# Multi-head cross-attention with output projection, residual and layer normalisation

A Trainium2 kernel in raw Bass, and a series of changes to it. Each change is traced through the code, then its result is given.

The kernel runs 16 batches of 256 queries against 77 keys with 16 heads of width 16, and each engine walks the same numbered steps so that several batches are in flight at once. TensorE forms projections, block-diagonal score tiles, scores for the maxima and weighted values in PSUM; ScalarE rounds high parts and takes exponentials; VectorE takes remainders, maxima and the normalisation; GpSimd takes further remainders and finishes the rows; SP issues most DMAs. Queries are kept as rounded copies `q_low` and `q_high` and a remainder `q_lo`, two slots of two batches each, and 32 rows of each rounded copy are overwritten with the row maxima that shift the scores. Keys sit in four slots of `kblk`, and setup buffers are overlaid later by `result`, `y`, `p32` and others. Ordering comes from explicit semaphores, with thresholds computed from the step number by `S.wait`.

## The inputs

The reference program's inputs, by name, type and shape:

~~~text
x: float32 [16, 256, 256]
ctx_1024: float32 [16, 77, 256]
L0_xattn_W_qkv: float32 [768, 256]
L0_xattn_b_qkv: float32 [768]
L0_xattn_W_o: float32 [256, 256]
L0_xattn_b_o: float32 [256]
L0_xattn_ln_gamma: float32 [256]
L0_xattn_ln_beta: float32 [256]
~~~

## The kernel

This version passes the check below. Parts that the changes do not touch are left out, as marked.

~~~python
import math
from contextlib import ExitStack
import concourse.bass as bass
from concourse import mybir
F32 = mybir.dt.float32
F32R = mybir.dt.float32r
BF16 = mybir.dt.bfloat16
FP16 = mybir.dt.float16
U32 = mybir.dt.uint32
ALU = mybir.AluOpType
ACT = mybir.ActivationFunctionType
AX = mybir.AxisListType
B, SQ, D, SKV, H = 16, 256, 256, 77, 16
DK = D // H
P = 128
HALVES = 2
HH = H // HALVES
KC = D // P
QT = SQ // P
PAIR = 2 * SQ
PACKED = HH * SKV
TILES = -(-PACKED // P)
WIDE = TILES * P
UNITS = HALVES * TILES // 2
DMAX_HEADS = HH // 2
DMAX = QT * HALVES * 2
VW = DK + 1
VP = 3
GROUP = 4
GROUPS = B // GROUP
GK = GROUP * SKV
KSLOTS = 4
PSLOTS = 4
P32SLOTS = 2
MROWS = 32
LOW_TILES = 3
MIX_LOW = SKV * HH // 2 // P * P
MIX_HIGH = -(-SKV * HH // 2 // P) * P
LN_EPS = 1e-5
SCALE = 1.0 / math.sqrt(DK)
EXP_SHIFT = 10 * math.log(2.0)
LAST_STEP = B + 2
def segments():
    out = []
    for t in range(TILES):
        for h in range(HH):
            a, b = max(P * t, SKV * h), min(P * (t + 1), SKV * (h + 1))
            if a < b:
                out.append((t, h, a - P * t, a - SKV * h, b - a, len(out)))
    return out
SEGMENTS = segments()
NSEG = len(SEGMENTS)
class Step:
    def __init__(self, first):
        self.first = s = first
        self.scores = 0 <= s < B
        self.maxima = -1 <= s < B - 1
        self.output = 0 <= s - 1 < B
        self.norm = 0 <= s - 2 < B
        self.store = 0 <= s - 3 < B
        self.project_q = s % 2 == 0 and 0 <= s <= B - 4
        self.load_x = s % 2 == 0 and 0 <= s <= B - 6
        self.split_x = s % 2 == 1 and 1 <= s <= B - 5
        self.load_k = s % 2 == 0 and 2 <= s <= B - 4
    def lin(self, a, c, by=1):
        return (a * self.first + c) // by
    def wait(self, eng, sem, a, c, by=1):
        if self.lin(a, c, by) > 0:
            eng.wait_ge(sem, self.lin(a, c, by))
    def batch(self, tensor, back, axis):
        return tensor[self.first - back] if axis == 0 else tensor[:, self.first - back]
def all_steps(emit):
    for s in range(LAST_STEP + 1):
        emit(Step(s))
def cross_attention_kernel(nc, xT, x, cT, wqT, wkT, wvT, woT, bias_cols, bias_rows, ident,
                           minus_low, minus_high, out):
    ctx = ExitStack()
    with ctx:
        def sb(name, shape, dt, stack=ctx):
            return stack.enter_context(nc.sbuf_tensor(name, shape, dt))
        def sem(name):
            return ctx.enter_context(nc.semaphore(name))
# ... lines 83 to 105 left out
        early = ExitStack()
        vparts = sb("vparts", [SKV, B, H, VP, VW], BF16, early)
        w_raw = sb("w_raw", [P, 4, KC, D], F32, early)
        wk_h, wk_l = sb("wk_h", [P, KC, D], F32R, early), sb("wk_l", [P, KC, D], F32R, early)
        wv_h, wv_l = sb("wv_h", [P, KC, D], F32R, early), sb("wv_l", [P, KC, D], F32R, early)
        c_raw = sb("c_raw", [P, 2, KC, GK], F32, early)
        c_h, c_l = sb("c_h", [P, 2, KC, GK], F32R, early), sb("c_l", [P, 2, KC, GK], F32R, early)
        vrest = sb("vrest", [SKV, 2, 2, D], F32, early)
        early.close()
        q_mix = [sb("q_mix0", [P, HALVES, 2, PAIR], F32R)]
        result = sb("result", [P, 2, QT, D], F32)
        y = sb("y", [P, QT, D], F32)
        used = 4 * (HALVES * 2 * PAIR + 2 * QT * D + QT * D)
        sb("unused", [P, (2 * B * H * VP * VW - used) // 4], F32)
        p32 = sb("p32", [P, P32SLOTS, 2, SQ], F32)
        p_h, p_l = sb("p_h", [P, PSLOTS, 2, SQ], FP16), sb("p_l", [P, PSLOTS, 2, SQ], FP16)
        ctx_n = sb("ctx_n", [P, QT, D], F32)
        ctx_h, ctx_l = sb("ctx_h", [P, HALVES, SQ], F32R), sb("ctx_l", [P, HALVES, SQ], F32R)
        x_rows = sb("x_rows", [P, 2, QT, D], F32)
        q_mix.append(sb("q_mix1", [P, HALVES, 2, PAIR], F32R))
        def bank(name, shape):
            return ctx.enter_context(nc.psum_tensor(name, shape, F32))
        ps_s = [bank(f"ps_s{n}", [P, 2, SQ]) for n in range(2)]
        ps_acc = [bank(f"ps_acc{n}", [P, 512]) for n in range(2)]
        ps_d = [bank(f"ps_d{n}", [P, 512]) for n in range(2)]
        ps_x = [bank(f"ps_x{n}", [P, 512]) for n in range(2)]
        ld_w = [sem(f"ld_w{n}") for n in range(4)]
        ld_c = [sem(f"ld_c{n}") for n in range(2)]
        ld_cols, ld_rows, ld_ident, ld_minus = sem("ld_cols"), sem("ld_rows"), sem("ld_ident"), sem("ld_minus")
        ld_xT = sem("ld_xT")
        ld_k = [sem(f"ld_k{n}") for n in range(2)]
        ld_twin = [sem(f"ld_twin{n}") for n in range(2)]
        ld_mix = [sem(f"ld_mix{n}") for n in range(2)]
        ld_v = [sem(f"ld_v{n}") for n in range(2)]
        ld_x = [sem(f"ld_x{n}") for n in range(2)]
        st_out = [sem(f"st_out{n}") for n in range(2)]
        st_last = sem("st_last")
        cleared_k = [sem(f"cleared_k{n}") for n in range(2)]
        cleared_v, cleared_parts, cleared_m = sem("cleared_v"), sem("cleared_parts"), sem("cleared_m")
        minus_set, minus_copied, shift_set = sem("minus_set"), sem("minus_copied"), sem("shift_set")
        w_hi, w_lo = sem("w_hi"), sem("w_lo")
        c_hi, c_lo = sem("c_hi"), sem("c_lo")
        bo_done = sem("bo_done")
        pe_bo, pe_k, pe_v = sem("pe_bo"), sem("pe_k"), sem("pe_v")
        k_hi, k_lo = sem("k_hi"), sem("k_lo")
# ... lines 151 to 160 left out
        centred, scaled, result_done, finished = sem("centred"), sem("scaled"), sem("result_done"), sem("finished")
        block = ctx.enter_context(nc.Block())
        xT_v = xT.rearrange("(k p) q -> p k q", p=P)
        cT_v = cT.rearrange("(k p) q -> p k q", p=P)
        x_v = x.rearrange("(b t p) d -> b p t d", p=P, t=QT)
        out_v = out.rearrange("(b t p) d -> b p t d", p=P, t=QT)
        WK, WV, WQ, WO = range(4)
        split_w = {WK: (wk_h, wk_l), WV: (wv_h, wv_l), WQ: (wq_h, wq_l), WO: (wo_h, wo_l)}
        V_TASKS = B // 2
        def merged(t):
            return (t + 1) * P <= MIX_LOW or t * P >= MIX_HIGH
        def context_turned(s, f):
            return (ps_d[0], 0) if s == B and f else (ps_x[0], f * SQ)
        low_rows, high_rows = slice(P - MROWS, P), slice(0, MROWS)
        low_cols, high_cols = LOW_TILES * P, PACKED - LOW_TILES * P
        v_batch = HALVES * NSEG * VP * VW
        stage = vblk_all[:, (B - 2) * v_batch:].bitcast(F32)
        stage_low = stage[low_rows, 0:HALVES * low_cols].rearrange("p (f c) -> p f c", f=HALVES)
        stage_high = stage[high_rows, 0:HALVES * high_cols].rearrange("p (f c) -> p f c", f=HALVES)
        @block.sync
        def _(sp):
            def load_weight(n, w):
                sp.dma_start(w_raw[:, n], w.rearrange("(k p) n -> p k n", p=P)).then_inc(ld_w[n], 16)
            def load_k(batch, slot):
                for h in range(HH):
                    rows = slice(DK * h, DK * (h + 1))
                    sp.dma_start(
                        kblk[rows, 2 * slot:2 * slot + 2, :, :, SKV * h:SKV * (h + 1)].rearrange("p b f l k -> p (b f l) k").bitcast(F32),
                        kT[rows, bass.ds(batch, 2)].rearrange("p b f l k -> p (b f l) k").bitcast(F32)).then_inc(ld_k[slot], 16)
            def load_twins(batch, slot):
                for h in range(HH):
                    rows, twin = slice(DK * h, DK * (h + 1)), slice((DK * h + P // 2) % P, (DK * h + P // 2) % P + DK)
                    k0, k1 = SKV * h, SKV * (h + 1)
                    k0, k1 = (k0, min(k1, MIX_LOW)) if h < HH // 2 else (max(k0, MIX_HIGH), k1)
                    sp.dma_start(kblk[twin, 2 * slot:2 * slot + 2, :, 0, k0:k1].rearrange("p b f k -> p (b f) k").bitcast(F32),
                                 kT[rows, bass.ds(batch, 2), :, 0, k0 - SKV * h:k1 - SKV * h]
                                 .rearrange("p b f k -> p (b f) k").bitcast(F32),
                                 allow_slow_non_contiguous=k1 - k0 == 1).then_inc(ld_twin[slot], 16)
            def load_mix(slot):
                low, high = slice(0, P // 2), slice(P // 2, P)
                for part, to, source, rows in ((0, low, q_low, low), (0, high, q_lo, low),
                                               (1, low, q_lo, high), (1, high, q_high, high)):
                    sp.dma_start(q_mix[slot][to, :, part].bitcast(F32), source[slot][rows].bitcast(F32)).then_inc(ld_mix[slot], 16)
            def load_v(part):
                sp.wait_ge(cleared_v, (1, 3)[part])
                for done in (v_hi, v_mid, v_low):
                    sp.wait_ge(done, V_TASKS // 2 * (part + 1))
                b0, b1 = HALVES * B // 2 * part, HALVES * B // 2 * (part + 1)
                src = vparts[:].rearrange("p b (f h) v w -> p (b f) h (v w)", h=HH)
                dst = vblk.rearrange("p b f n v w -> p (b f) n (v w)")
                for t, h, row, key, n, seg in SEGMENTS:
                    sp.dma_start(dst[row:row + n, b0:b1, seg], src[key:key + n, b0:b1, h]).then_inc(ld_v[part], 16)
            load_weight(WK, wkT)
            load_weight(WV, wvT)
            load_weight(WQ, wqT)
            sp.dma_start(xT_raw[:], xT_v[:, :, 0:PAIR]).then_inc(ld_xT, 16)
            sp.dma_start(stage_low, minus_low).then_inc(ld_minus, 16)
            sp.dma_start(stage_high, minus_high).then_inc(ld_minus, 16)
# ... lines 219 to 225 left out
            sp.wait_ge(x_lo, 1)
            sp.dma_start(xT_raw[:], xT_v[:, :, PAIR:2 * PAIR]).then_inc(ld_xT, 16)
            sp.wait_ge(cleared_k[1], 2)
            sp.wait_ge(minus_set, 2)
            for slot in range(1, KSLOTS):
                for rows, c0, c1 in ((low_rows, 0, low_cols), (high_rows, low_cols, PACKED)):
                    sp.dma_start(kblk[rows, slot, :, 1, c0:c1].bitcast(F32),
                                 kblk[rows, 0, :, 1, c0:c1].bitcast(F32)).then_inc(minus_copied, 16)
            load_k(2, 1)
            load_v(0)
            def step(S):
                s = S.first
                if S.load_x:
                    S.wait(sp, x_lo, 1, 4, by=2)
                    sp.dma_start(xT_raw[:], xT_v[:, :, bass.ds(S.lin(SQ, 4 * SQ), PAIR)]).then_inc(ld_xT, 16)
                if S.load_k:
                    if s == 2:
                        sp.wait_ge(k_lo, HALVES * GROUPS)
                    S.wait(sp, pe_s, UNITS, 0)
                    load_k(S.lin(1, 2), (s // 2 + 1) % 2)
                    load_twins(S.lin(1, 2), (s // 2 + 1) % 2)
                if S.scores:
                    if s == 0:
                        sp.wait_ge(pe_v, V_TASKS)
                        sp.wait_ge(pe_bo, 1)
                    S.wait(sp, y_done, 1, -1)
                    sp.dma_start(x_rows[:, s % 2], S.batch(x_v, 0, 0)).then_inc(ld_x[s % 2], 16)
                if s == 0:
                    load_twins(2, 1)
                if s == 1:
                    load_v(1)
                if S.store:
                    if s < LAST_STEP:
                        S.wait(sp, result_done, 1, -2)
                        sp.dma_start(S.batch(out_v, 3, 0), result[:, (s - 3) % 2]).then_inc(st_out[(s - 3) % 2], 16)
                    else:
                        for t in range(QT):
                            sp.wait_ge(finished, t + 1)
                            sp.dma_start(out_v[B - 1][:, t], result[:, (B - 1) % 2, t]).then_inc(st_last, 16)
                if S.project_q:
                    S.wait(sp, q_lo_done, 1, 4)
                    if s == 2:
                        sp.wait_ge(ld_v[1], 16 * NSEG)
                    load_mix((s // 2 + 1) % 2)
            all_steps(step)
            sp.wait_ge(st_out[0], 16 * B // 2)
            sp.wait_ge(st_out[1], 16 * (B // 2 - 1))
            sp.wait_ge(st_last, 16 * QT)
        @block.tensor
        def _(pe):
            def mm(o, w, m, start, stop):
                return nc.tensor.matmul(o, w, m, start=start, stop=stop, skip_group_check=True)
            def three(o, w, m):
                for k in range(KC):
                    ins = chunk(o, w, m, k, k == 0)
                return ins
            def chunk(o, w, m, k, start):
                for a, b in ((0, 0), (0, 1), (1, 0)):
                    ins = mm(o, w(a, k), m(b, k), start and (a, b) == (0, 0), k == KC - 1 and (a, b) == (1, 0))
                return ins
            def project_k(g):
                if g:
                    pe.wait_ge(c_lo, g + 1)
                for f in range(HALVES):
# ... lines 290 to 303 left out
                    if g == 2:
                        pe.wait_ge(q_lo_done, f + 1)
                    elif g:
                        pe.wait_ge(k_lo, HALVES * (g - 1) + f + 1)
                    three(ps_x[f][:, 0:GK], lambda a, k: (wk_h, wk_l)[a][:, k, f * P:(f + 1) * P],
                          lambda b, k: (c_h, c_l)[b][:, g % 2, k, :]).then_inc(pe_k, 1)
            def project_v(g, n):
                if g:
                    pe.wait_ge(v_rest1, 2 * g + n - 1)
                for j in range(2):
                    at = (2 * n + j) * SKV
                    ins = three(ps_acc[n][0:SKV, j * D:(j + 1) * D],
                                lambda a, k: (c_h, c_l)[a][:, g % 2, k, at:at + SKV],
                                lambda b, k: (wv_h, wv_l)[b][:, k, :])
                ins.then_inc(pe_v, 1)
            def project_q(f):
                three(ps_x[f][:], lambda a, k: (wq_h, wq_l)[a][:, k, f * P:(f + 1) * P],
                      lambda b, k: (xT_h, xT_l)[b][:, k, :]).then_inc(pe_q, 1)
# ... lines 322 to 329 left out
            for f in range(HALVES):
                pe.wait_ge(k_lo, HALVES + f + 1)
                project_q(f)
            def step(S, between={}):
                s = S.first
                nb = s + 1
                def max_bank(j):
                    return ps_d[((DMAX + 1) * nb + j) % 2]
                def max_scores(j):
                    t, f, n = j // 4, j // 2 % 2, j % 2
                    rows = slice(n * P // 2, (n + 1) * P // 2)
                    if j == 0:
                        if nb % 2 == 0:
                            S.wait(pe, ld_k[nb // 2 % 2], 16 * HH, 16 * HH * (5 - nb % 4), by=4)
                            S.wait(pe, q_hi, 1, 3)
                        S.wait(pe, max_done, DMAX, DMAX)
                    elif j == 1:
                        S.wait(pe, m_done, 1, 1)
                    else:
                        S.wait(pe, max_done, DMAX, DMAX + j - 1)
                    q0 = nb % 2 * SQ + t * P
                    mm(max_bank(j)[:, 0:DMAX_HEADS * SKV], q_low[nb // 2 % 2][rows, f, q0:q0 + P],
                       kblk[rows, nb % KSLOTS, f, 0, n * DMAX_HEADS * SKV:(n + 1) * DMAX_HEADS * SKV],
                       True, True).then_inc(pe_d, 1)
                def turn_maxima():
                    S.wait(pe, max_done, DMAX, 2 * DMAX)
                    for t in range(QT):
                        ins = nc.tensor.transpose(max_bank(DMAX)[0:MROWS, t * P:(t + 1) * P], maxima[:, t, :], ident_sb[:])
                    ins.then_inc(pe_m, 1)
                def score_tile(u, n):
                    f, t = divmod(2 * u + n, TILES)
                    if n == 0:
                        S.wait(pe, exp16, UNITS, u - 1)
                        if s == 0 and u == 1:
                            pe.wait_ge(bo_done, 1)
                    if u == 0 and n == 0:
                        S.wait(pe, m_done, 1, 1)
                        S.wait(pe, q_lo_done, 1, 2 - s % 2)
                        if s == 0:
                            pe.wait_ge(minus_copied, 2 * (KSLOTS - 1) * 16)
                        elif s % 2 == 0:
                            S.wait(pe, ld_twin[s // 2 % 2], 16 * HH, 16 * HH * (s % 4), by=4)
                            S.wait(pe, ld_mix[s // 2 % 2], 16 * 4, 16 * 4 * (s % 4), by=4)
                    tile = slice(t * P, (t + 1) * P)
                    cols = slice(s % 2 * SQ, (s % 2 + 1) * SQ)
                    slot = s // 2 % 2
                    q = (q_low if t < LOW_TILES else q_high)[slot][:, f, cols]
                    o = ps_s[(UNITS * s + u) % 2][:, n, :]
                    if s >= 2 and merged(t):
                        mm(o, kblk[:, s % KSLOTS, f, 0, tile], q_mix[slot][:, f, t >= LOW_TILES, cols], True, False)
                    else:
                        mm(o, kblk[:, s % KSLOTS, f, 0, tile], q, True, False)
                        mm(o, kblk[:, s % KSLOTS, f, 0, tile], q_lo[slot][:, f, cols], False, False)
                    ins = mm(o, kblk[:, s % KSLOTS, f, 1, tile], q, False, True)
                    if n == 1:
                        ins.then_inc(pe_s, 1)
                def weigh(u, n, back):
                    g = 2 * u + n
                    f, t = divmod(g, TILES)
                    slot = (UNITS * (s - back) + u) % PSLOTS
                    heads = [x[1] for x in SEGMENTS if x[0] == t]
                    s0 = [x[5] for x in SEGMENTS if x[0] == t][0]
# ... lines 392 to 395 left out
                    if g == 0:
                        if s == B // 2:
                            pe.wait_ge(ld_v[1], 16 * NSEG)
                        if s == 0:
                            pe.wait_ge(ld_v[0], 16 * NSEG)
                            pe.wait_ge(v_rest1, V_TASKS)
                    for qt in range(QT):
# ... lines 403 to 410 left out
                def turn_context(*halves):
                    S.wait(pe, norm_done, HALVES, halves[-1] - 1)
                    if S.project_q:
                        S.wait(pe, q_lo_done, 1, 3)
                    else:
                        S.wait(pe, ctx_lo, 1, -1)
                    for f in halves:
                        bank, at = context_turned(s, f)
                        for qt in range(QT):
                            ins = nc.tensor.transpose(bank[:, at + qt * P:at + (qt + 1) * P],
                                                      ctx_n[:, qt, f * P:(f + 1) * P], ident_sb[:])
                    ins.then_inc(pe_t, 1)
                def project_out(*halves):
                    S.wait(pe, ctx_lo, 1, halves[-1] if s == B else 0)
                    if S.project_q:
                        S.wait(pe, q_lo_done, 1, 4)
                    else:
                        S.wait(pe, y_done, 1, -1)
# ... lines 429 to 438 left out
                def next_q(f):
                    if s == 0:
                        pe.wait_ge(k_lo, HALVES * (GROUPS - 1) + f + 1)
                    if f == 0:
                        S.wait(pe, x_lo, 1, 4, by=2)
                        S.wait(pe, ctx_lo, 1, -1)
                    else:
                        S.wait(pe, y_done, 1, -1)
                    project_q(f)
# ... lines 448 to 475 left out
            def project_bias():
                for k in range(KC):
                    ins = mm(ps_s[1][:, 0, :], bv_sb[:, k:k + 1].to_broadcast([P, P]), w_raw[:, WO, k, :], k == 0, k == KC - 1)
                ins.then_inc(pe_bo, 1)
# ... lines 480 to 484 left out
            def bias_and_key():
                project_bias()
                project_k(2)
# ... lines 488 to 493 left out
        def _(act):
            copy, add = ACT.Copy, ACT.Identity
            weights = list(split_w.items())
            def load_context(g):
                act.dma_start(c_raw[:, g % 2], cT_v[:, :, g * GK:(g + 1) * GK]).then_inc(ld_c[g % 2], 16)
# ... lines 499 to 503 left out
            def weight_hi(n):
                w, (hi, _) = weights[n]
                act.wait_ge(ld_w[w], 16)
                nc.scalar.activation(hi[:], w_raw[:, w], copy).then_inc(w_hi, 1)
            def context_hi(g):
                act.wait_ge(ld_c[g % 2], 16 * (g // 2 + 1))
                if g >= 2:
                    act.wait_ge(pe_v, 2 * (g - 1))
                nc.scalar.activation(c_h[:, g % 2], c_raw[:, g % 2], copy).then_inc(c_hi, 1)
            def key_hi(g):
                for f in range(HALVES):
                    act.wait_ge(pe_k, HALVES * g + f + 1)
                    nc.scalar.activation(kT[:, GROUP * g:GROUP * (g + 1), f, 0, :],
                                         ps_x[f][:, 0:GK].rearrange("p (b k) -> p b k", k=SKV), add,
                                         bias=bk_sb[:, f:f + 1]).then_inc(k_hi, 1)
            def value_part(v, part):
                return vparts[:, 2 * v:2 * v + 2, :, part, 0:DK].rearrange("p b h w -> p (b h) w")
            def value_hi(v):
                act.wait_ge(pe_v, v + 1)
                nc.scalar.activation(value_part(v, 0), ps_acc[v % 2][0:SKV, :].rearrange("p (n w) -> p n w", w=DK),
                                     copy).then_inc(v_hi, 1)
            def value_mid(v):
                act.wait_ge(v_rest1, v + 1)
                nc.scalar.activation(value_part(v, 1), vrest[:, v % 2].rearrange("p b (h w) -> p (b h) w", w=DK),
                                     copy).then_inc(v_mid, 1)
            def query_hi(f, slot):
                nc.scalar.activation(q_low[slot][:, f], ps_x[f][:], add, bias=bq_sb[:, f:f + 1])
                nc.scalar.activation(q_high[slot][:, f], ps_x[f][:], add, bias=bq_sb[:, f:f + 1]).then_inc(q_hi, 1)
            def split_x():
                nc.scalar.activation(xT_h[:], xT_raw[:], copy).then_inc(x_hi, 1)
            weight_hi(0)
            context_hi(0)
            weight_hi(1)
            act.wait_ge(ld_cols, 16)
            key_hi(0)
            context_hi(1)
            act.wait_ge(c_lo, 1)
# ... lines 541 to 544 left out
            split_x()
            value_hi(1)
            key_hi(1)
            value_mid(0)
            value_mid(1)
            value_hi(2)
            context_hi(2)
            for f in range(HALVES):
                act.wait_ge(pe_q, f + 1)
                query_hi(f, 0)
            def step(S):
                s = S.first
                def exponentials(u):
                    S.wait(act, pe_s, UNITS, u + 1)
                    S.wait(act, rest16, UNITS, u + 1 - P32SLOTS)
                    S.wait(act, pe_e, UNITS, u + 1 - PSLOTS)
                    if s == 0 and u == 0:
                        act.wait_ge(pe_bo, 1)
                        act.wait_ge(w_lo, 4)
                    n = UNITS * s + u
                    nc.scalar.activation(p32[:, n % P32SLOTS], ps_s[n % 2][:], ACT.Exp, scale=SCALE)
                    nc.scalar.activation(p_h[:, n % PSLOTS], ps_s[n % 2][:], ACT.Exp, scale=SCALE).then_inc(exp16, 1)
                def context_hi_part(*halves):
                    f, n = halves[0], len(halves)
                    S.wait(act, pe_t, 1, f if s == B else 0)
                    S.wait(act, pe_o, 1, -1)
                    bank, at = context_turned(s, f)
                    nc.scalar.activation(ctx_h[:, f:f + n], bank[:, at:at + n * SQ].rearrange("p (f q) -> p f q", q=SQ),
                                         copy).then_inc(ctx_hi, 1)
                def write_maxima():
                    S.wait(act, pe_m, 1, 2)
                    if s == -1:
                        act.wait_ge(shift_set, 1)
                    nb = s + 1
                    cols = slice(nb % 2 * SQ, (nb % 2 + 1) * SQ)
                    m = ps_d[((DMAX + 1) * nb + DMAX) % 2][0:MROWS, 0:SQ].unsqueeze(1).broadcast_to([MROWS, HALVES, SQ])
                    nc.scalar.activation(q_low[nb // 2 % 2][low_rows, :, cols], m, add, bias=shift[low_rows, 0:1])
                    nc.scalar.activation(q_high[nb // 2 % 2][high_rows, :, cols], m, add,
                                         bias=shift[high_rows, 0:1]).then_inc(m_done, 1)
                for u in range(UNITS):
                    if u == 4 and S.maxima:
                        write_maxima()
                    if u == 3 and S.output and s < B and S.project_q:
                        context_hi_part(0, 1)
                    if S.scores:
                        exponentials(u)
                    if s == 0 and u < 2:
                        value_mid(V_TASKS - 2 + u)
                    if u < HALVES and S.project_q:
                        S.wait(act, pe_q, 1, 3 + u)
                        S.wait(act, pe_s, UNITS, 0)
                        query_hi(u, (s // 2 + 1) % 2)
                    if u == (2 if S.project_q else 1) and S.store and s < LAST_STEP:
                        S.wait(act, root_done, 1, -2)
                        S.wait(act, centred, QT, -2 * QT)
                        for t in range(QT):
                            r = result[:, (s - 3) % 2, t]
                            nc.scalar.activation(r, r, copy, scale=rs_y[:, (s - 3) % 2, t:t + 1]).then_inc(scaled, 1)
                    if s == B and u == 0:
                        context_hi_part(0)
                        context_hi_part(1)
                    if u == 3 and S.output and s < B and not S.project_q:
                        context_hi_part(0, 1)
                    if u == 3 and S.split_x:
                        S.wait(act, ld_xT, 8, 8 * 5)
                        S.wait(act, pe_q, 1, 3)
                        split_x()
# ... lines 612 to 632 left out
        def _(dve):
            weights = list(split_w.items())
            v_ = nc.vector
            def lo(out_, whole, hi):
                return v_.tensor_tensor(out_, whole, hi.bitcast(F32), ALU.subtract)
            def lo_biased(out_, whole, bias, hi):
                return v_.scalar_tensor_tensor(out_, whole, bias, hi.bitcast(F32), ALU.add, ALU.subtract)
            v_.memset(shift[:], -EXP_SHIFT / SCALE).then_inc(shift_set, 1)
            v_.memset(kblk[:, 0].bitcast(F32), 0.0).then_inc(cleared_k[0], 1)
            v_.memset(maxima[:], 0.0).then_inc(cleared_m, 1)
            def weight_lo(n):
                w, (hi, low) = weights[n]
                dve.wait_ge(w_hi, n + 1)
                lo(low[:], w_raw[:, w], hi[:]).then_inc(w_lo, 1)
            def context_lo(g):
                dve.wait_ge(c_hi, g + 1)
                lo(c_l[:, g % 2], c_raw[:, g % 2], c_h[:, g % 2]).then_inc(c_lo, 1)
            def key_lo(g):
                for f in range(HALVES):
                    dve.wait_ge(k_hi, HALVES * g + f + 1)
                    part = kT[:, GROUP * g:GROUP * (g + 1), f]
                    lo_biased(part[:, :, 1, :], ps_x[f][:, 0:GK].rearrange("p (b k) -> p b k", k=SKV),
                              bk_sb[:, f:f + 1], part[:, :, 0, :]).then_inc(k_lo, 1)
            def value_part(v, part):
                return vparts[:, 2 * v:2 * v + 2, :, part, 0:DK].rearrange("p b h w -> p (b h) w")
            def value_rest(v):
                dve.wait_ge(v_hi, v + 1)
                if v >= 2:
                    dve.wait_ge(v_low, v - 1)
                v_.tensor_tensor(vrest[:, v % 2].rearrange("p b (h w) -> p (b h) w", w=DK),
                                 ps_acc[v % 2][0:SKV, :].rearrange("p (n w) -> p n w", w=DK),
                                 value_part(v, 0), ALU.subtract).then_inc(v_rest1, 1)
            def query_lo(f, slot):
                lo_biased(q_lo[slot][:, f], ps_x[f][:], bq_sb[:, f:f + 1], q_high[slot][:, f]).then_inc(q_lo_done, 1)
            def split_x():
                lo(xT_l[:], xT_raw[:], xT_h[:]).then_inc(x_lo, 1)
            def set_minus():
                dve.wait_ge(cleared_k[0], 1)
                dve.wait_ge(ld_minus, 32)
                v_.tensor_copy(kblk[low_rows, 0, :, 1, 0:low_cols], stage_low).then_inc(minus_set, 1)
                v_.tensor_copy(kblk[high_rows, 0, :, 1, low_cols:PACKED], stage_high).then_inc(minus_set, 1)
            weight_lo(0)
            context_lo(0)
# ... lines 676 to 688 left out
            for f in range(HALVES):
                dve.wait_ge(q_hi, f + 1)
                query_lo(f, 0)
            def step(S, between={}):
# ... lines 693 to 697 left out
                def accumulated(f):
                    return ps_acc[f][:, 0:QT * HH * VW].rearrange("p (t h w) -> p t h w", t=QT, w=VW)
                def max_of(j):
                    t, f, n = j // 4, j // 2 % 2, j % 2
                    S.wait(dve, pe_d, DMAX, DMAX + j + 1)
                    if j == 0:
                        S.wait(dve, pe_m, 1, 1)
                    h0 = f * HH + n * DMAX_HEADS
                    v_.tensor_reduce(maxima[:, t, h0:h0 + DMAX_HEADS],
                                     ps_d[((DMAX + 1) * (s + 1) + j) % 2][:, 0:DMAX_HEADS * SKV]
                                     .rearrange("p (h k) -> p h k", k=SKV), AX.X, ALU.max).then_inc(max_done, 1)
                    if j in between:
                        between[j]()
                def denominators(f):
                    S.wait(dve, pe_e, UNITS, 0 if f else UNITS // 2 + 1 - UNITS)
                    v_.reciprocal(recip[:, f], accumulated(f)[:, :, :, DK]).then_inc(rec_done, 1)
                def normalize(f):
                    S.wait(dve, rec_done, HALVES, f + 1 - HALVES)
                    if f == 0:
                        S.wait(dve, pe_t, 1, -1)
                    v_.tensor_tensor(ctx_n[:, :, f * P:(f + 1) * P].rearrange("p t (h w) -> p t h w", w=DK),
                                     accumulated(f)[:, :, :, 0:DK],
                                     recip[:, f].unsqueeze(3).broadcast_to([P, QT, HH, DK]),
                                     ALU.mult).then_inc(norm_done, 1)
                def bias_x():
                    slot = (s - 1) % 2
                    S.wait(dve, ld_x[slot], 8, 8 - 8 * slot)
                    v_.tensor_tensor(x_rows[:, slot], x_rows[:, slot], bo_sb.unsqueeze(1).broadcast_to([P, QT, D]),
                                     ALU.add).then_inc(x_biased, 1)
                def residual():
                    if s == 2:
                        dve.wait_ge(ld_v[1], 16 * NSEG)
                    S.wait(dve, pe_o, 1, -1)
                    S.wait(dve, x_biased, 1, -1)
                    if not last:
                        S.wait(dve, centred, QT, -2 * QT)
                    v_.tensor_tensor(y_s.rearrange("p t d -> p (t d)"), ps_x[1][:],
                                     x_rows[:, s % 2].rearrange("p t d -> p (t d)"), ALU.add).then_inc(y_done, 1)
                def statistics(t):
                    v_.bn_stats(stats[:, t], y_s[:, t]).then_inc(stats_done, 1)
                def aggregate():
                    S.wait(dve, eps_added, 1, -2)
                    for t in range(QT):
                        v_.bn_aggr(meanvar[:, t], stats[:, t]).then_inc(var_done, 1)
                def centre(t):
                    o = s % 2
                    if t == 0:
                        S.wait(dve, var_done, QT, -QT)
                        S.wait(dve, st_out[o], 8, -16 - 8 * o)
                    v_.scalar_tensor_tensor(result[:, o, t], y_s[:, t], meanvar[:, t, 0:1], gamma_sb,
                                            ALU.subtract, ALU.mult).then_inc(centred, 1)
                def context_lo_part(*halves):
                    f, n = halves[0], len(halves)
                    S.wait(dve, ctx_hi, 1, f if s == B else 0)
                    S.wait(dve, pe_o, 1, -1)
                    bank, at = context_turned(s, f)
                    lo(ctx_l[:, f:f + n], bank[:, at:at + n * SQ].rearrange("p (f q) -> p f q", q=SQ),
                       ctx_h[:, f:f + n]).then_inc(ctx_lo, 1)
                def queries(f):
                    S.wait(dve, q_hi, 1, 3 + f)
                    query_lo(f, (s // 2 + 1) % 2)
                def when(on, *what):
                    if on:
                        for fn, *args in what:
                            fn(*args)
                if last:
# ... lines 764 to 774 left out
                    for t in range(QT):
                        r = result[:, (B - 1) % 2, t]
                        v_.scalar_tensor_tensor(r, r, rs_y[:, (B - 1) % 2, t:t + 1], beta_sb, ALU.mult, ALU.add).then_inc(finished, 1)
                    return
                when(S.output, (denominators, 0))
# ... lines 780 to 807 left out
                if S.split_x:
                    S.wait(dve, x_hi, 1, 5, by=2)
                    split_x()
            def values(g):
                value_rest(2 * g)
                value_rest(2 * g + 1)
            def output_bias():
                dve.wait_ge(ld_rows, 16)
                dve.wait_ge(pe_bo, 1)
                v_.tensor_tensor(bo_sb, ps_s[1][:, 0, :], bo_sb, ALU.add).then_inc(bo_done, 1)
            def split_second_x():
                dve.wait_ge(x_hi, 2)
                split_x()
# ... lines 821 to 828 left out
        def _(pool):
            g_ = nc.gpsimd
            g_.memset(minus_half[:], -0.5).then_inc(half_set, 1)
            g_.memset(kblk[:, 1].bitcast(F32), 0.0).then_inc(cleared_k[1], 1)
            g_.memset(kblk[:, 2:KSLOTS].bitcast(F32), 0.0).then_inc(cleared_k[1], 1)
            g_.memset(vparts[:, :, :, 0, DK:VW], 1.0).then_inc(cleared_parts, 1)
            g_.memset(vparts[:, :, :, 1:VP, DK:VW], 0.0).then_inc(cleared_parts, 1)
            words = vblk_all[:].bitcast(U32)
            staged = (B - 2) * v_batch // 2
            def value_low(v):
                pool.wait_ge(v_mid, v + 1)
                g_.tensor_tensor(vparts[:, 2 * v:2 * v + 2, :, 2, 0:DK].rearrange("p b h w -> p (b h) w"),
                                 vrest[:, v % 2].rearrange("p b (h w) -> p (b h) w", w=DK),
                                 vparts[:, 2 * v:2 * v + 2, :, 1, 0:DK].rearrange("p b h w -> p (b h) w"),
                                 ALU.subtract).then_inc(v_low, 1)
# ... lines 844 to 853 left out
            def step(S):
                s = S.first
                for u in range(UNITS):
                    if S.scores:
                        n = UNITS * s + u
                        S.wait(pool, exp16, UNITS, u + 1)
                        if s == 0 and u == 0:
                            pool.wait_ge(pe_k, HALVES * GROUPS)
                        g_.tensor_tensor(p_l[:, n % PSLOTS], p32[:, n % P32SLOTS], p_h[:, n % PSLOTS],
                                         ALU.subtract).then_inc(rest16, 1)
                    if s == 0 and u in (2, 3):
                        value_low(V_TASKS - 4 + u)
                    if u == (2 if s < B - 1 else 4) and S.store and s < LAST_STEP:
                        r = result[:, (s - 3) % 2]
                        S.wait(pool, scaled, QT, -2 * QT)
                        g_.tensor_tensor(r, r, beta_sb.unsqueeze(1).broadcast_to([P, QT, D]),
                                         ALU.add).then_inc(result_done, 1)
                    if u == 3 and S.output and s != B - 1:
                        slot = (s - 1) % 2
                        xr = x_rows[:, slot]
                        S.wait(pool, ld_x[slot], 8, 8 - 8 * slot)
                        if s == 1:
                            pool.wait_ge(bo_done, 1)
                        g_.tensor_tensor(xr, xr, bo_sb.unsqueeze(1).broadcast_to([P, QT, D]), ALU.add).then_inc(x_biased, 1)
                if S.norm:
                    slot = s % 2
                    S.wait(pool, var_done, QT, -QT)
                    S.wait(pool, root_done, 1, -3)
                    g_.tensor_scalar(rs_v[:, slot], meanvar_all[:, int(s == B + 1), :, 1], LN_EPS, 1.0,
                                     ALU.add, ALU.mult).then_inc(eps_added, 1)
                    S.wait(pool, eps_added, 1, -1)
                    S.wait(pool, scaled, QT, -3 * QT)
                    if s == 2:
                        pool.wait_ge(half_set, 1)
                    g_.tensor_tensor(rs_y[:, slot], rs_v[:, slot], minus_half[:], ALU.pow).then_inc(root_done, 1)
            all_steps(step)
def kernel(x, ctx_1024, L0_xattn_W_qkv, L0_xattn_b_qkv, L0_xattn_W_o, L0_xattn_b_o, L0_xattn_ln_gamma,
# ... lines 891 to 911 left out
    ins = [nc.dram_tensor(f"in_{k}", list(a.shape), F32, kind="ExternalInput").ap() for k, a in arrays.items()]
    out = nc.dram_tensor("out_dram", [B * SQ, D], F32, kind="ExternalOutput").ap()
# ... lines 914 to 917 left out
~~~

## The check

Each version is built for the chip and then run in the instruction-level simulator with its race detector on. The run must end, and the outputs must be finite and agree with the reference within bounds. A version can fail by a data race (a PSUM bank conflict among them), a semaphore race, a deadlock, NaN or inf, wrong values, a read of memory that it has not written, or a refusal by the build. The simulator fills memory that was never written with NaN and refuses most reads of bytes that still belong to an earlier tile.

## Change 1, to the kernel above

~~~diff
--- before.py
+++ after.py
@@ -138,6 +138,7 @@
         ld_mix = [sem(f"ld_mix{n}") for n in range(2)]
         ld_v = [sem(f"ld_v{n}") for n in range(2)]
         ld_x = [sem(f"ld_x{n}") for n in range(2)]
+        ld_high = [sem(f"ld_high{n}") for n in range(2)]
         st_out = [sem(f"st_out{n}") for n in range(2)]
         st_last = sem("st_last")
         cleared_k = [sem(f"cleared_k{n}") for n in range(2)]
@@ -199,8 +200,11 @@
             def load_mix(slot):
                 low, high = slice(0, P // 2), slice(P // 2, P)
                 for part, to, source, rows in ((0, low, q_low, low), (0, high, q_lo, low),
-                                               (1, low, q_lo, high), (1, high, q_high, high)):
+                                               (1, low, q_lo, high), (1, high, q_low, high)):
                     sp.dma_start(q_mix[slot][to, :, part].bitcast(F32), source[slot][rows].bitcast(F32)).then_inc(ld_mix[slot], 16)
+            def load_high(slot):
+                rows = slice(MROWS, P)
+                sp.dma_start(q_high[slot][rows].bitcast(F32), q_low[slot][rows].bitcast(F32)).then_inc(ld_high[slot], 16)
             def load_v(part):
                 sp.wait_ge(cleared_v, (1, 3)[part])
                 for done in (v_hi, v_mid, v_low):
@@ -263,6 +267,8 @@
                             sp.wait_ge(finished, t + 1)
                             sp.dma_start(out_v[B - 1][:, t], result[:, (B - 1) % 2, t]).then_inc(st_last, 16)
                 if S.project_q:
+                    S.wait(sp, q_hi, 1, 4)
+                    load_high((s // 2 + 1) % 2)
                     S.wait(sp, q_lo_done, 1, 4)
                     if s == 2:
                         sp.wait_ge(ld_v[1], 16 * NSEG)
@@ -368,6 +374,7 @@
                         if s == 0:
                             pe.wait_ge(minus_copied, 2 * (KSLOTS - 1) * 16)
                         elif s % 2 == 0:
+                            S.wait(pe, ld_high[s // 2 % 2], 16, 16 * (s % 4), by=4)
                             S.wait(pe, ld_twin[s // 2 % 2], 16 * HH, 16 * HH * (s % 4), by=4)
                             S.wait(pe, ld_mix[s // 2 % 2], 16 * 4, 16 * 4 * (s % 4), by=4)
                     tile = slice(t * P, (t + 1) * P)
@@ -576,6 +583,9 @@
                     if s == -1:
                         act.wait_ge(shift_set, 1)
                     nb = s + 1
+                    if nb % 2 == 0:
+                        S.wait(act, ld_high[nb // 2 % 2], 16, 16 + 16 * (nb % 4), by=4)
+                        S.wait(act, ld_mix[nb // 2 % 2], 16 * 4, 16 * 4 + 16 * 4 * (nb % 4), by=4)
                     cols = slice(nb % 2 * SQ, (nb % 2 + 1) * SQ)
                     m = ps_d[((DMAX + 1) * nb + DMAX) % 2][0:MROWS, 0:SQ].unsqueeze(1).broadcast_to([MROWS, HALVES, SQ])
                     nc.scalar.activation(q_low[nb // 2 % 2][low_rows, :, cols], m, add, bias=shift[low_rows, 0:1])
@@ -663,7 +673,7 @@
                                  ps_acc[v % 2][0:SKV, :].rearrange("p (n w) -> p n w", w=DK),
                                  value_part(v, 0), ALU.subtract).then_inc(v_rest1, 1)
             def query_lo(f, slot):
-                lo_biased(q_lo[slot][:, f], ps_x[f][:], bq_sb[:, f:f + 1], q_high[slot][:, f]).then_inc(q_lo_done, 1)
+                lo_biased(q_lo[slot][:, f], ps_x[f][:], bq_sb[:, f:f + 1], q_low[slot][:, f]).then_inc(q_lo_done, 1)
             def split_x():
                 lo(xT_l[:], xT_raw[:], xT_h[:]).then_inc(x_lo, 1)
             def set_minus():
~~~

`load_high` now copies rows 32 to 127 of `q_high` from `q_low` by DMA, counted on `ld_high`, and `load_mix` and `query_lo` read `q_low` where they read `q_high`. Two things are to be checked: whether every read of `q_low` by `query_lo`, `load_high` and `load_mix` ends before `write_maxima` overwrites `low_rows`, and whether each `ld_high` and `ld_mix` threshold matches the copies issued for its slot.

`load_mix` follows `S.wait(sp, q_lo_done, 1, 4)`. With two `query_lo` increments in the prologue and two per projecting step, s + 4 includes both halves of step s, so the copies on `ld_mix` start after `query_lo` has read `q_low`. `write_maxima` at even `nb` waits for the slot's `ld_high` and `ld_mix`; odd `nb` comes later in the same ACT program. At `nb = 0` both thresholds are 0 and no copy has read slot 0. There `pe_m` needs eight `max_done` increments from instructions behind `query_lo` on VectorE, whose queue the Trainium skill's PSUM page calls strict FIFO. All three reads end before the overwrite.

Copies go to slot 1 at steps 0, 4, 8, 12 and to slot 0 at 2, 6, 10, each time adding 16 to `ld_high` and 64 to `ld_mix`. In `write_maxima` s is nb - 1, so the thresholds are 4(nb + nb % 4) and 16(nb + nb % 4): 16 and 64 at nb = 2 and 4, 32 and 128 at 6 and 8, 64 and 256 at 14. `score_tile` gets the same numbers from its own s. Each equals what its slot was issued.

Verdict: it passes the check.

Result: the version passed the check.

## Change 2, to the kernel above

~~~diff
--- before.py
+++ after.py
@@ -34,8 +34,6 @@
 P32SLOTS = 2
 MROWS = 32
 LOW_TILES = 3
-MIX_LOW = SKV * HH // 2 // P * P
-MIX_HIGH = -(-SKV * HH // 2 // P) * P
 LN_EPS = 1e-5
 SCALE = 1.0 / math.sqrt(DK)
 EXP_SHIFT = 10 * math.log(2.0)
@@ -134,8 +132,6 @@
         ld_cols, ld_rows, ld_ident, ld_minus = sem("ld_cols"), sem("ld_rows"), sem("ld_ident"), sem("ld_minus")
         ld_xT = sem("ld_xT")
         ld_k = [sem(f"ld_k{n}") for n in range(2)]
-        ld_twin = [sem(f"ld_twin{n}") for n in range(2)]
-        ld_mix = [sem(f"ld_mix{n}") for n in range(2)]
         ld_v = [sem(f"ld_v{n}") for n in range(2)]
         ld_x = [sem(f"ld_x{n}") for n in range(2)]
         st_out = [sem(f"st_out{n}") for n in range(2)]
@@ -167,8 +163,6 @@
         WK, WV, WQ, WO = range(4)
         split_w = {WK: (wk_h, wk_l), WV: (wv_h, wv_l), WQ: (wq_h, wq_l), WO: (wo_h, wo_l)}
         V_TASKS = B // 2
-        def merged(t):
-            return (t + 1) * P <= MIX_LOW or t * P >= MIX_HIGH
         def context_turned(s, f):
             return (ps_d[0], 0) if s == B and f else (ps_x[0], f * SQ)
         low_rows, high_rows = slice(P - MROWS, P), slice(0, MROWS)
@@ -187,20 +181,6 @@
                     sp.dma_start(
                         kblk[rows, 2 * slot:2 * slot + 2, :, :, SKV * h:SKV * (h + 1)].rearrange("p b f l k -> p (b f l) k").bitcast(F32),
                         kT[rows, bass.ds(batch, 2)].rearrange("p b f l k -> p (b f l) k").bitcast(F32)).then_inc(ld_k[slot], 16)
-            def load_twins(batch, slot):
-                for h in range(HH):
-                    rows, twin = slice(DK * h, DK * (h + 1)), slice((DK * h + P // 2) % P, (DK * h + P // 2) % P + DK)
-                    k0, k1 = SKV * h, SKV * (h + 1)
-                    k0, k1 = (k0, min(k1, MIX_LOW)) if h < HH // 2 else (max(k0, MIX_HIGH), k1)
-                    sp.dma_start(kblk[twin, 2 * slot:2 * slot + 2, :, 0, k0:k1].rearrange("p b f k -> p (b f) k").bitcast(F32),
-                                 kT[rows, bass.ds(batch, 2), :, 0, k0 - SKV * h:k1 - SKV * h]
-                                 .rearrange("p b f k -> p (b f) k").bitcast(F32),
-                                 allow_slow_non_contiguous=k1 - k0 == 1).then_inc(ld_twin[slot], 16)
-            def load_mix(slot):
-                low, high = slice(0, P // 2), slice(P // 2, P)
-                for part, to, source, rows in ((0, low, q_low, low), (0, high, q_lo, low),
-                                               (1, low, q_lo, high), (1, high, q_high, high)):
-                    sp.dma_start(q_mix[slot][to, :, part].bitcast(F32), source[slot][rows].bitcast(F32)).then_inc(ld_mix[slot], 16)
             def load_v(part):
                 sp.wait_ge(cleared_v, (1, 3)[part])
                 for done in (v_hi, v_mid, v_low):
@@ -243,15 +223,12 @@
                         sp.wait_ge(k_lo, HALVES * GROUPS)
                     S.wait(sp, pe_s, UNITS, 0)
                     load_k(S.lin(1, 2), (s // 2 + 1) % 2)
-                    load_twins(S.lin(1, 2), (s // 2 + 1) % 2)
                 if S.scores:
                     if s == 0:
                         sp.wait_ge(pe_v, V_TASKS)
                         sp.wait_ge(pe_bo, 1)
                     S.wait(sp, y_done, 1, -1)
                     sp.dma_start(x_rows[:, s % 2], S.batch(x_v, 0, 0)).then_inc(ld_x[s % 2], 16)
-                if s == 0:
-                    load_twins(2, 1)
                 if s == 1:
                     load_v(1)
                 if S.store:
@@ -262,11 +239,6 @@
                         for t in range(QT):
                             sp.wait_ge(finished, t + 1)
                             sp.dma_start(out_v[B - 1][:, t], result[:, (B - 1) % 2, t]).then_inc(st_last, 16)
-                if S.project_q:
-                    S.wait(sp, q_lo_done, 1, 4)
-                    if s == 2:
-                        sp.wait_ge(ld_v[1], 16 * NSEG)
-                    load_mix((s // 2 + 1) % 2)
             all_steps(step)
             sp.wait_ge(st_out[0], 16 * B // 2)
             sp.wait_ge(st_out[1], 16 * (B // 2 - 1))
@@ -337,7 +309,6 @@
                     return ps_d[((DMAX + 1) * nb + j) % 2]
                 def max_scores(j):
                     t, f, n = j // 4, j // 2 % 2, j % 2
-                    rows = slice(n * P // 2, (n + 1) * P // 2)
                     if j == 0:
                         if nb % 2 == 0:
                             S.wait(pe, ld_k[nb // 2 % 2], 16 * HH, 16 * HH * (5 - nb % 4), by=4)
@@ -348,8 +319,8 @@
                     else:
                         S.wait(pe, max_done, DMAX, DMAX + j - 1)
                     q0 = nb % 2 * SQ + t * P
-                    mm(max_bank(j)[:, 0:DMAX_HEADS * SKV], q_low[nb // 2 % 2][rows, f, q0:q0 + P],
-                       kblk[rows, nb % KSLOTS, f, 0, n * DMAX_HEADS * SKV:(n + 1) * DMAX_HEADS * SKV],
+                    mm(max_bank(j)[:, 0:DMAX_HEADS * SKV], q_low[nb // 2 % 2][:, f, q0:q0 + P],
+                       kblk[:, nb % KSLOTS, f, 0, n * DMAX_HEADS * SKV:(n + 1) * DMAX_HEADS * SKV],
                        True, True).then_inc(pe_d, 1)
                 def turn_maxima():
                     S.wait(pe, max_done, DMAX, 2 * DMAX)
@@ -367,19 +338,13 @@
                         S.wait(pe, q_lo_done, 1, 2 - s % 2)
                         if s == 0:
                             pe.wait_ge(minus_copied, 2 * (KSLOTS - 1) * 16)
-                        elif s % 2 == 0:
-                            S.wait(pe, ld_twin[s // 2 % 2], 16 * HH, 16 * HH * (s % 4), by=4)
-                            S.wait(pe, ld_mix[s // 2 % 2], 16 * 4, 16 * 4 * (s % 4), by=4)
                     tile = slice(t * P, (t + 1) * P)
                     cols = slice(s % 2 * SQ, (s % 2 + 1) * SQ)
                     slot = s // 2 % 2
                     q = (q_low if t < LOW_TILES else q_high)[slot][:, f, cols]
                     o = ps_s[(UNITS * s + u) % 2][:, n, :]
-                    if s >= 2 and merged(t):
-                        mm(o, kblk[:, s % KSLOTS, f, 0, tile], q_mix[slot][:, f, t >= LOW_TILES, cols], True, False)
-                    else:
-                        mm(o, kblk[:, s % KSLOTS, f, 0, tile], q, True, False)
-                        mm(o, kblk[:, s % KSLOTS, f, 0, tile], q_lo[slot][:, f, cols], False, False)
+                    mm(o, kblk[:, s % KSLOTS, f, 0, tile], q, True, False)
+                    mm(o, kblk[:, s % KSLOTS, f, 0, tile], q_lo[slot][:, f, cols], False, False)
                     ins = mm(o, kblk[:, s % KSLOTS, f, 1, tile], q, False, True)
                     if n == 1:
                         ins.then_inc(pe_s, 1)
~~~

The change removes the twin keys, the mixed queries and their semaphores, so each score tile takes three matmuls and `max_scores` contracts over all partitions. Two things are to be checked: whether the rows of `kblk` outside a head's own hold zeros wherever `max_scores` reads them, and whether the remaining waits order the accesses that `ld_twin`, `ld_mix` and the `ld_v[1]` wait on `sp` also ordered.

`max_scores` reads plane 0 of `kblk`. The memsets of `kblk[:, 0]`, `kblk[:, 1]` and `kblk[:, 2:KSLOTS]` clear all 128 partitions, and `load_k` puts head h only in rows 16h to 16h + 15 of columns 77h to 77h + 76. `set_minus` and the `minus_copied` DMAs write plane 1. The added rows belong to the same memsets as the 64 rows read before, and `ld_k` still covers the keys: 128 at `nb = 2`, 256 at `nb = 4`. With `load_twins` gone those rows hold zeros, and finite queries times zero add nothing.

`ld_twin` and `ld_mix` counted writes to twin rows and `q_mix`, which are deleted together with their readers. The `q_lo` matmul stands behind `S.wait(pe, q_lo_done, 1, 2 - s % 2)`, 4 at step 2: two from the prologue, two from step 0. `load_k` keeps `S.wait(sp, pe_s, UNITS, 0)`. The `ld_v[1]` wait on `sp` stood before `load_mix`, whose `q_mix0` lies over `vparts`; for `y` in that region `residual` keeps `dve.wait_ge(ld_v[1], 16 * NSEG)` at step 2. The remaining accesses stay ordered.

Verdict: it passes the check.

Result: the version passed the check.

## Change 3, on top of change 1

~~~diff
--- before.py
+++ after.py
@@ -534,8 +534,7 @@
                 nc.scalar.activation(value_part(v, 1), vrest[:, v % 2].rearrange("p b (h w) -> p (b h) w", w=DK),
                                      copy).then_inc(v_mid, 1)
             def query_hi(f, slot):
-                nc.scalar.activation(q_low[slot][:, f], ps_x[f][:], add, bias=bq_sb[:, f:f + 1])
-                nc.scalar.activation(q_high[slot][:, f], ps_x[f][:], add, bias=bq_sb[:, f:f + 1]).then_inc(q_hi, 1)
+                nc.scalar.activation(q_low[slot][:, f], ps_x[f][:], add, bias=bq_sb[:, f:f + 1]).then_inc(q_hi, 1)
             def split_x():
                 nc.scalar.activation(xT_h[:], xT_raw[:], copy).then_inc(x_hi, 1)
             weight_hi(0)
@@ -558,6 +557,7 @@
             context_hi(2)
             for f in range(HALVES):
                 act.wait_ge(pe_q, f + 1)
+                nc.scalar.activation(q_high[0][:, f], ps_x[f][:], add, bias=bq_sb[:, f:f + 1])
                 query_hi(f, 0)
             def step(S):
                 s = S.first
~~~

`query_hi` now writes only `q_low`, and the activation into `q_high` remains only for slot 0 in the prologue. Two things are to be checked: whether `load_high` and `write_maxima` together fill every row of `q_high` that later score tiles read, and whether the DMA write into `q_high` waits until the matmuls that read the slot's previous contents have finished.

`load_high` copies rows 32 to 127, both halves and all 512 columns, after `S.wait(sp, q_hi, 1, 4)`, a count that includes both `query_hi` calls of the step. `write_maxima` fills rows 0 to 31, 256 columns per batch, so the two batches of a slot fill 512. Score tiles 3 and 4 read `q_high[slot]` behind `m_done` at s + 1 and behind `ld_high`, 16 at steps 2 and 4; odd steps follow in the same PE program. `query_lo` and `load_mix` read `q_low`. Batches 0 and 1 use slot 0, filled by the prologue activation. Every row that is read has been filled.

At step s the copy replaces the queries of batches s - 2 and s - 1. `query_hi` stands behind `S.wait(act, pe_s, UNITS, 0)`, which is 5s: five units for every batch below s. The Trainium skill's TensorE page has matmuls complete in program order, so the reads of `q_high` before those increments are over. `q_hi` is raised after that wait, and SP waits for it before issuing `load_high`. At step 0 slot 1 has no earlier reader, so the overwrite is ordered throughout.

Verdict: it passes the check.

Result: the version passed the check.

## Change 4, on top of change 3

~~~diff
--- before.py
+++ after.py
@@ -200,7 +200,7 @@
             def load_mix(slot):
                 low, high = slice(0, P // 2), slice(P // 2, P)
                 for part, to, source, rows in ((0, low, q_low, low), (0, high, q_lo, low),
-                                               (1, low, q_lo, high), (1, high, q_low, high)):
+                                               (1, low, q_lo, high), (1, high, q_high, high)):
                     sp.dma_start(q_mix[slot][to, :, part].bitcast(F32), source[slot][rows].bitcast(F32)).then_inc(ld_mix[slot], 16)
             def load_high(slot):
                 rows = slice(MROWS, P)
~~~

The last copy in `load_mix` takes rows 64 to 127 from `q_high` instead of `q_low`. Two things are to be checked: whether the `load_high` write to those rows of `q_high` has landed before `load_mix` reads them, and whether `write_maxima` leaves those rows of `q_high` unchanged until the copy counted on `ld_mix` has ended.

In a projecting step SP runs `S.wait(sp, q_hi, 1, 4)`, `load_high`, `S.wait(sp, q_lo_done, 1, 4)` and `load_mix`. At step 0 both helpers take slot 1. `load_high` writes rows 32 to 127 of `q_high[1]` and reports on `ld_high[1]`, 16 once landed. The wait between them asks `q_lo_done` for 4, which counts four `query_lo` subtractions on DVE; these read `q_low`, `ps_x` and the bias, so they say nothing about the copy. `ld_high[1]` is asked for by `score_tile` and `write_maxima` in later steps.

The last copy of `load_mix` therefore reads rows 64 to 127 of `q_high[1]` with `ld_high[1]` unawaited. Both DMAs go through SP's queue, but the Trainium skill's DMA page says that the same queue or engine does not order a read after an earlier DMA's write; only the completion semaphore does. `query_hi` writes only `q_low`, so the copy alone supplies these bytes.

`write_maxima` touches rows 0 to 31 of `q_high` and waits for `ld_mix` first, so the second place holds. At the first, a read races with the write it depends on.

Verdict: it fails with a data race.

Result: the version failed with a data race.

~~~text
RaceCondition: Single-core race (core 0)
READ(q_high1) without proper synchronization with prior op WRITE(q_high1) that updates ld_high1 to 16, but this READ only waited on ld_high1 >= 0. Both are SDMA packets (numbered per (queue, engine) ring, over the whole run, in the order their producers registered them): prior is packets on HWDGE queue of SP (qSPDynamicHW) engines 0,1,2,3,4,5,6,7,8,9,10,11,12,13,14,15 (#54 on engine 0); current is packets on HWDGE queue of SP (qSPDynamicHW) engines 0,1,2,3,4,5,6,7,8,9,10,11,12,13,14,15 (#58 on engine 0): the two DMAs spray these bytes over their engines differently (or the simulator does not k [cut]
[cut]
~~~

## Change 5, to the kernel above

~~~diff
--- before.py
+++ after.py
@@ -250,8 +250,6 @@
                         sp.wait_ge(pe_bo, 1)
                     S.wait(sp, y_done, 1, -1)
                     sp.dma_start(x_rows[:, s % 2], S.batch(x_v, 0, 0)).then_inc(ld_x[s % 2], 16)
-                if s == 0:
-                    load_twins(2, 1)
                 if s == 1:
                     load_v(1)
                 if S.store:
~~~

The change deletes the `load_twins(2, 1)` call that `sp` makes at step 0. Two things are to be checked: whether `ld_twin[1]` still reaches each value that `score_tile` waits for, and whether the twin rows of `kblk` for batches 2 and 3 hold the keys that the merged matmul with `q_mix` needs.

At step 2 `score_tile` takes slot 1 and waits on `ld_twin[1]` for (128 · 2 + 128 · 2) / 4 = 128, eight DMAs of 16. The remaining `load_twins` call runs under `S.load_k` with slot `(s // 2 + 1) % 2`: step 2 feeds slot 0, and slot 1 gets its first increments at step 4. At PE's wait `ld_twin[1]` is 0.

SP must reach step 4 to raise it. On the way it asks `y_done` for 1 in step 2, a count made by DVE's `residual`, and DVE's `max_of(0)` of that step asks `pe_d` for 25 where `nb` = 0, 1 and 2 supply 24. In step 4 itself `S.wait(sp, pe_s, UNITS, 0)` asks for 20 ahead of `load_twins`. PE stands before its first tile of step 2, so `pe_s` is 10. PE waits for SP and SP for PE: a closed circle.

The second place is at fault too: the twin rows of `kblk` slots 2 and 3 hold the memset's zeros, so merged tiles would lose the `q_lo` term. Those matmuls stand behind the wait and never issue.

Verdict: it deadlocks.

Result: the version deadlocked.

~~~text
DeadlockException: Deadlock detected!
simulate(): machine quiescent with 12 timeline(s) still parked — deadlock:
  Core 0: PE waits for SP, SP waits for DVE, DVE waits for PE.
  Core 0: PE is stuck at I-873 (EventSemaphore, just before kernel.py:275): ld_twin1 (Sem114) is 0 and must be >= 128. SP I-176 (DMACopy, kernel.py:195) would add 16, but comes 17 instructions after I-154, where SP is stuck; 23 more instructions would add to it.
  Core 0: SP is stuck at I-154 (DMACopy, kernel.py:252): y_done (Sem166) is 0 and must be >= 1. DVE I-4353 (TensorTensor, kernel.py:732) would add 1, but comes 6 instructions after I-4343, where DVE is stuck; 15 more instructions would add to it.
[cut]
~~~

## Change 6, on top of change 3

~~~diff
--- before.py
+++ after.py
@@ -343,7 +343,6 @@
                     return ps_d[((DMAX + 1) * nb + j) % 2]
                 def max_scores(j):
                     t, f, n = j // 4, j // 2 % 2, j % 2
-                    rows = slice(n * P // 2, (n + 1) * P // 2)
                     if j == 0:
                         if nb % 2 == 0:
                             S.wait(pe, ld_k[nb // 2 % 2], 16 * HH, 16 * HH * (5 - nb % 4), by=4)
@@ -354,8 +353,8 @@
                     else:
                         S.wait(pe, max_done, DMAX, DMAX + j - 1)
                     q0 = nb % 2 * SQ + t * P
-                    mm(max_bank(j)[:, 0:DMAX_HEADS * SKV], q_low[nb // 2 % 2][rows, f, q0:q0 + P],
-                       kblk[rows, nb % KSLOTS, f, 0, n * DMAX_HEADS * SKV:(n + 1) * DMAX_HEADS * SKV],
+                    mm(max_bank(j)[:, 0:DMAX_HEADS * SKV], q_low[nb // 2 % 2][:, f, q0:q0 + P],
+                       kblk[:, nb % KSLOTS, f, 0, n * DMAX_HEADS * SKV:(n + 1) * DMAX_HEADS * SKV],
                        True, True).then_inc(pe_d, 1)
                 def turn_maxima():
                     S.wait(pe, max_done, DMAX, 2 * DMAX)
~~~

`max_scores` now contracts over all 128 partitions of `q_low` and `kblk` instead of the 64 rows of its half of the heads. Two things are to be checked: whether the added rows of `kblk` contribute zero to every head's maximum, and whether the waits in `max_scores` order its reads of those rows against every DMA that writes them.

`load_twins` copies head h's keys into rows (16h + 64) % 128 of plane 0, in the head's own columns: rows 64 to 79, columns 0 to 76, for head 0. With n = 0, `max_scores` takes columns 0 to 307, heads 0 to 3. The old slice stopped at row 63; the full one includes rows 64 to 127, where `q_low` holds the queries of heads 4 to 7. Once twins are there, another head's products enter the maximum, so the added rows do not contribute zero.

The twins of batches 2 and 3 are issued by SP at step 0, `load_twins(2, 1)`, and counted on `ld_twin[1]`. PE forms the maxima of batch 2 in step 1. At j = 0 its waits ask `ld_k[1]` for 128, `q_hi` for 4 and `max_done` for 16; the 128 are the eight DMAs of `load_k(2, 1)`. `ld_twin[1]` is first asked for by `score_tile` at step 2. The matmul thus reads rows 64 to 79 of `kblk` slot 2 unordered with the DMA writing them.

That race is caught at the access, before any output with a wrong maximum is compared.

Verdict: it fails with a data race.

Result: the version failed with a data race.

~~~text
RaceCondition: Single-core race (core 0)
READ(kblk) without proper synchronization with prior op WRITE(kblk) that updates ld_twin1 to 16, but this READ only waited on ld_twin1 >= 0. The prior op is SDMA packets on HWDGE queue of SP (qSPDynamicHW) engines 0,1,2,3,4,5,6,7,8,9,10,11,12,13,14,15 (#46 on engine 0).
Prior Instruction I-111 :  SP DMACopy out=[dt.float32@kblk_set+660480:[[10240, 16], [1280, 4], [1, 77]]] in=[dt.float32@kT_set+616:[[4928, 16], [154, 4], [1, 77]]] queue=qSPDynamicHW mode=Copy oob_is_err=True cce_op=AluOpType.bypass single_packet=False ant_dge_precooked=False  update:S[ld_twin1]+=16
[cut]
~~~

## Change 7, on top of change 2

~~~diff
--- before.py
+++ after.py
@@ -110,17 +110,15 @@
         c_h, c_l = sb("c_h", [P, 2, KC, GK], F32R, early), sb("c_l", [P, 2, KC, GK], F32R, early)
         vrest = sb("vrest", [SKV, 2, 2, D], F32, early)
         early.close()
-        q_mix = [sb("q_mix0", [P, HALVES, 2, PAIR], F32R)]
         result = sb("result", [P, 2, QT, D], F32)
         y = sb("y", [P, QT, D], F32)
-        used = 4 * (HALVES * 2 * PAIR + 2 * QT * D + QT * D)
+        used = 4 * (2 * QT * D + QT * D)
         sb("unused", [P, (2 * B * H * VP * VW - used) // 4], F32)
         p32 = sb("p32", [P, P32SLOTS, 2, SQ], F32)
         p_h, p_l = sb("p_h", [P, PSLOTS, 2, SQ], FP16), sb("p_l", [P, PSLOTS, 2, SQ], FP16)
         ctx_n = sb("ctx_n", [P, QT, D], F32)
         ctx_h, ctx_l = sb("ctx_h", [P, HALVES, SQ], F32R), sb("ctx_l", [P, HALVES, SQ], F32R)
         x_rows = sb("x_rows", [P, 2, QT, D], F32)
-        q_mix.append(sb("q_mix1", [P, HALVES, 2, PAIR], F32R))
         def bank(name, shape):
             return ctx.enter_context(nc.psum_tensor(name, shape, F32))
         ps_s = [bank(f"ps_s{n}", [P, 2, SQ]) for n in range(2)]
~~~

The change drops both `q_mix` buffers and enlarges `unused` by the bytes that `q_mix0` held. Two things are to be checked: whether `result` and `y`, now at the start of the region that `vparts` used, are first written only after `load_v` has read `vparts`, and whether the new `used` keeps `p32` and the buffers behind it at their former addresses.

`result` now takes bytes 0 to 4095 of each partition of the region and `y` bytes 4096 to 6143. A batch of `vparts` is 16 · 3 · 17 · 2 = 1632 bytes, so both lie over batches 0 to 3, which `load_v(0)` reads. PE waits for `ld_v[0]` at `16 * NSEG` before its first weighing at step 0, and DVE's `denominators(0)` at step 1 asks `pe_e` for 3 weighed units of batch 0. `residual`, the writer of `y`, first runs at step 2 and also waits for `ld_v[1]`; `centre`, the writer of `result`, needs `var_done` from the statistics of that `y`. Both writes therefore come after `load_v` has read `vparts`.

`vparts` takes 2 · 16 · 16 · 3 · 17 = 26112 bytes per partition. Before, `used` was 14336 and `unused` had 2944 words; now `used` is 4 · 1536 = 6144 and `unused` has 4992. The 2048 added words are the 8192 bytes of `q_mix0`, and both sums are 26112, so `p32` and what follows keep their addresses. `q_mix1` came after `x_rows`, the last of them, and its removal moves none of these.

Verdict: it passes the check.

Result: the version passed the check.

## Change 8, on top of change 7

~~~diff
--- before.py
+++ after.py
@@ -490,8 +490,7 @@
                 nc.scalar.activation(value_part(v, 1), vrest[:, v % 2].rearrange("p b (h w) -> p (b h) w", w=DK),
                                      copy).then_inc(v_mid, 1)
             def query_hi(f, slot):
-                nc.scalar.activation(q_low[slot][:, f], ps_x[f][:], add, bias=bq_sb[:, f:f + 1])
-                nc.scalar.activation(q_high[slot][:, f], ps_x[f][:], add, bias=bq_sb[:, f:f + 1]).then_inc(q_hi, 1)
+                nc.scalar.activation(q_low[slot][:, f], ps_x[f][:], add, bias=bq_sb[:, f:f + 1]).then_inc(q_hi, 1)
             def split_x():
                 nc.scalar.activation(xT_h[:], xT_raw[:], copy).then_inc(x_hi, 1)
             weight_hi(0)
@@ -514,6 +513,7 @@
             context_hi(2)
             for f in range(HALVES):
                 act.wait_ge(pe_q, f + 1)
+                nc.scalar.activation(q_high[0][:, f], ps_x[f][:], add, bias=bq_sb[:, f:f + 1])
                 query_hi(f, 0)
             def step(S):
                 s = S.first
~~~

`query_hi` now writes only `q_low`, while a separate activation in the prologue writes `q_high` for slot 0. Two things are to be checked: whether every element of `q_high` that `query_lo` and `score_tile` read holds the current batches' queries in both slots, and whether a `q_hi` increment still covers all the writes that its waiters rely on.

The activation that the diff removes wrote all of `q_high[slot][:, f]` on every `query_hi` call; its replacement names `q_high[0]` and runs only in the prologue. At step 0 the projection is for batches 2 and 3, slot `(0 // 2 + 1) % 2` = 1, and `query_hi(u, 1)` now writes `q_low[1]` alone. `query_lo(f, 1)` subtracts `q_high[slot][:, f]` over all 128 partitions. `write_maxima` reaches slot 1 first at step 1, for `nb = 2`, and then only rows 0 to 31. DVE therefore reads `q_high[1]` at step 0 while it is still unwritten.

`q_hi` still rises twice per pair. DVE's `queries(0)` at step 0 asks for 3, and the third increment now reports the end of the `q_low[1]` activation. In the prologue the `q_high[0]` activation precedes it on ACT's FIFO, so slot 0 is covered there. For slot 1 the count is met with nothing in `q_high[1]`, and the wait lets the read through.

From step 2 slot 0 would also keep the queries of batches 0 and 1 for later batches. That fault comes later than the unwritten read at step 0.

Verdict: it reads memory that it has not written, or goes out of bounds.

Result: the version read memory that it had not written, or went out of bounds.

~~~text
RuntimeError: Attempt to read data for sbuf tensor q_high1 (id: 19) accessed memory that's uninitialized
~~~
